# A change to a kernel

A Trainium2 kernel in raw Bass for eight cores. Each change is traced through the code before it is run; then its result is given, and at the end why.

## The inputs

From the reference program:

~~~python
kernel_name = 'mk_adj_resnorm_d4_adj_r2_98d504'
~~~

The reference program's inputs, by name, type and shape, before any split over the cores:

~~~text
x: float32 [2048, 512]
adj: float32 [2048, 2048]
L1_gnn_rel_pair_index: int32 [10000, 2]
L1_gnn_Wq: float32 [512, 512]
L1_gnn_bq: float32 [512]
L1_gnn_Wk: float32 [512, 512]
L1_gnn_bk: float32 [512]
L2_gnn_adj_scaling_factor: float32 []
L2_gnn_weight: float32 [512, 512]
L2_gnn_wgt_alpha: float32 []
L2_gnn_act_alpha: float32 []
L2_gnn_act_alpha2: float32 []
L3_gnn_W_q: float32 [512, 512]
L3_gnn_b_q: float32 [512]
L3_gnn_W_k: float32 [512, 512]
L3_gnn_b_k: float32 [512]
L3_gnn_W_v: float32 [512, 512]
L3_gnn_b_v: float32 [512]
~~~

## The kernel

This version passes the check below. Parts that the changes do not touch are left out, as marked.

~~~python
from contextlib import ExitStack
import numpy as np
import concourse.bass as bass
import concourse.mybir as mybir
FP32 = mybir.dt.float32
FP16 = mybir.dt.float16
INT32 = mybir.dt.int32
ALU = mybir.AluOpType
ACT = mybir.ActivationFunctionType
AX = mybir.AxisListType
CORES = 8
P = 128
N = 2048
D = 512
T = N // P
# ... lines 16 to 18 left out
HT = HALF // P
# ... lines 20 to 30 left out
MAGIC = 12582912.0
ACT_STEPS = 15.0
WGT_STEPS = 7.0
ARENA = 79872
SLOTS = 3
MISS = 1e-11
LONE = 0.005
FAR = 4096.0
BATCH, BATCHES = 7, 2
ROUNDS = 2
TRIED = ((8, 2), (9, 3))
WARM_UP = 17
RESIDENT = 7
FILLERS = (((7, 0, 1, 0), (7, 1, 2, 1), (7, 2, 3, 2), (7, 3, 4, 3)),
           ((8, 0, 2, 4), (8, 2, 4, 5), (8, 4, 6, 6), (8, 6, 8, 7)),
# ... lines 46 to 52 stand in the diff
CHOICE_AT = 11
Q_AT = 2
T_AT = 3
SCORES_AT = (5, 6)
def ds(i, n):
    return bass.ds(i, n)
def wait_apart(eng, semaphore, n, waited):
    eng.wait_ge(semaphore, n)
    eng.sem_inc(waited, 1)
def convolve(pe, mem, m, b, tiles):
    for k in tiles:
        for h in range(2):
            w = mem.big[:, ds(m, 1), (h * T + k) * P:(h * T + k + 1) * P].rearrange("p a b -> p (a b)")
# ... lines 66 to 68 left out
def load_weights(eng, mem, a):
    for v, n in zip(mem.raw, ("W_q", "W_k", "W_vT")):
        eng.dma_start(v, a[n].rearrange("(k p) d -> p k d", p=P)).then_inc(mem.sem("weights_in"), 16)
def weights_high(act, mem, loaded):
    act.wait_ge(mem.sem("weights_in"), loaded)
    for v, pair in zip(mem.raw, mem.weight_pairs):
        act.activation(pair[:, 0], v, ACT.Copy, scale=S64).then_inc(mem.sem("weights_high"), 1)
def weights_low(dve, mem, pairs_before):
    for i, (v, pair) in enumerate(zip(mem.raw, mem.weight_pairs)):
# ... lines 78 to 86 left out
        self.psum = ctx.enter_context(nc.psum_tensor("psum", [P, 8, 512], FP32))
# ... lines 88 to 125 left out
def structured(nc, mem, a, x2_dram, rows_dram, out, flag, out_stored, CT, CHUNKS):
    mem.at = mem.at_first
# ... lines 128 to 132 left out
    psum, ident, carve, col = mem.psum, mem.ident, mem.carve, mem.col
    def S(name):
        return mem.sem(f"slots{CT}_{name}")
# ... lines 136 to 141 left out
    part_sum = [pair_b[:, 8 + n].rearrange("p h d -> p (h d)").bitcast(FP32) for n in range(len(FILLERS))]
    fillers = {job[0][0]: (n, job[-1][2]) for n, job in enumerate(FILLERS)}
# ... lines 144 to 147 left out
    wraw = pair_b[:, T - K4:T].rearrange("p k h d -> p (k h d)").bitcast(FP32).rearrange("p (k d) -> p k d", d=D)
# ... lines 149 to 151 left out
    wq8 = carve(73728, [K4, D], FP16)
# ... lines 153 to 173 left out
    after = pair_b.rearrange("p k h d -> p (k h d)")
# ... lines 175 to 199 left out
    wstats, wmv, wmean, wvar, wscale, wtmp = col(24), col(2), col(), col(), col(), [col() for _ in range(4)]
# ... lines 201 to 228 left out
    def bank(s):
        if s < 0:
            return RESIDENT
# ... lines 232 to 234 left out
    def bank_free(s):
        if s >= THIRD:
            m = s - THIRD
            return ("h_made", T - 1 + m) if m < 2 else ("h3_made", m - 1)
        if s < 0:
            return "part_sum", len(FILLERS)
        if s < SECOND + 3:
            users = [b for b in range(HT)] + [bank(n) for n in range(SECOND)]
            until = HT + s if s < SECOND else T
            return "w_made", max(n + 1 for n in range(until) if users[n] == bank(s))
        return "h_made", s - 3 - SECOND + 1
    def b_turned(t, k):
        return B[:, k, t * P:(t + 1) * P] if t < OWN else bT[t % 2][:, k, :]
    z_bank = (4, 5)
    UNITS = [(i, c) for i in range(OWN) for c in range(CHUNKS - 1)] + [(i, CHUNKS - 1) for i in range(OWN)]
# ... lines 250 to 255 stand in the diff
            sp.dma_start(a_diag, a["diag"]).then_inc(S("diag_in"), 16)
            for n in range(LOADS):
                if n >= SLOTS:
                    for name, value in slot_free(n - SLOTS):
                        sp.wait_ge(S(name), value)
                arrived = S(f"rows_in{n % SLOTS}")
                if n < T:
                    sp.dma_start(stage[n % SLOTS], a["adj"][n * P:(n + 1) * P, :]).then_inc(arrived, 16)
                    sp.dma_start(x[:, n, :], a["x"][n * P:(n + 1) * P, :]).then_inc(arrived, 16)
                else:
                    i, plain = divmod(n - CHECK, 2)
                    if plain:
                        sp.dma_start(plain_slot(i), a["adj"][i * P:(i + 1) * P, i * P:N]).then_inc(arrived, 16)
# ... lines 269 to 272 left out
                if n == SLOTS:
                    sp.wait_ge(S("r_turned"), 1)
                    sp.dma_start(rows_dram[0].rearrange("o (k p) -> (o k) p", p=P), r_turned)\
                        .then_inc(S("r_stored"), 16)
                if n == T - 1:
                    sp.wait_ge(S("r_stored"), 16)
                    sp.dma_start(r_row, rows_dram[0].to_broadcast([P, N])).then_inc(S("r_row"), 16)
                if n == CHECK + 1:
                    sp.dma_start(wraw, a["L2_w"].rearrange("(k p) d -> p k d", p=P)).then_inc(S("w_in"), 16)
            sp.wait_ge(S("miss"), T)
            sp.dma_start(raw3, a["W_k"].rearrange("(k p) d -> p k d", p=P)).then_inc(S("raw3_in"), 16)
            sp.wait_ge(S("w3_low"), 2)
            sp.dma_start(raw3, a["W_qT"].rearrange("(k p) d -> p k d", p=P)).then_inc(S("raw3_in"), 16)
            sp.wait_ge(S("d_turned"), 1)
            d_dram = rows_dram[1][:, 0:CT * P]
            sp.dma_start(d_dram.rearrange("o (k p) -> (o k) p", p=P), d_turned).then_inc(S("d_stored"), 16)
            sp.wait_ge(S("d_stored"), 16)
            sp.dma_start(d_row, d_dram.to_broadcast([P, CT * P])).then_inc(S("d_row"), 16)
            sp.wait_ge(S("w_made"), T)
            sp.wait_ge(S("v2_low"), T)
            sp.dma_start(b_q, a["b_q"]).then_inc(S("biases_in"), 16)
            sp.dma_start(b_k, a["b_k"]).then_inc(S("biases_in"), 16)
            sp.wait_ge(S("p3_done"), OWN)
# ... lines 296 to 301 stand in the diff
        @block.gpsimd
        def _(pool):
            step = [0]
            def chained(ins):
                step[0] += 1
                ins.then_inc(S("pool_chain"), 1)
                pool.wait_ge(S("pool_chain"), step[0])
            pool.memset(mem.minus_half, -0.5).then_inc(S("setup"), 1)
            pool.memset(ident[:], 0.0).then_inc(S("setup"), 1)
            pool.memset(mem.mean_matrix[:], 1.0 / P).then_inc(S("setup"), 1)
            pool.wait_ge(S("setup"), 3)
            pool.affine_select(out=ident[:], in_=ident[:], compare_op=ALU.not_equal, fill=1.0, base=0,
# ... lines 314 to 361 left out
                    .then_inc(S("gathered"), 16)
            def x2_again(t):
                if t >= CT:
                    return
                pool.indirect_dma_start(x[:, t, :], None, x2_dram,
                                        bass.IndirectOffsetOnAxis(ap=node_of[:, t - OWN:t - OWN + 1], axis=0))\
                    .then_inc(S(f"x2_in{t}"), 16)
            pool.wait_ge(S("node_of"), 1)
            pool.wait_ge(S("h_made"), T)
            gather(OWN)
            gather(OWN + 1)
            for b in range(2):
# ... lines 374 to 379 stand in the diff
                pool.wait_ge(S("rstd"), T + m + 1)
                gather(m + OWN + 2)
                x2_again(m + OWN + 1)
        @block.scalar
        def _(act):
            def summed(k):
                act.wait_ge(S(f"rows_in{k % SLOTS}"), landed(k))
                if k >= 2:
                    act.wait_ge(S("row_sum"), k - 1)
                act.activation(unread[k % 2], stage[k % SLOTS], ACT.Copy, accum_out=row_sum[:, k:k + 1])\
                    .then_inc(S("row_sum"), 1)
            def v1_high(k):
                act.wait_ge(S("dz"), k + 1)
                act.activation(v1[:, k, 0, :], x[:, k, :], ACT.Copy, scale=dz[:, k:k + 1]).then_inc(S("v1_high"), 1)
            def v2_high(i):
                act.wait_ge(S("w_made"), i + 1)
                if i == T - K4:
                    act.wait_ge(S("wq8"), 1)
                act.activation(v2[:, i, 0, :], hbuf[i % 2], ACT.Copy, scale=alpha[:, i:i + 1])\
                    .then_inc(S("v2_high"), 1)
            def squared(i):
                part = plain_slot(i)
                act.wait_ge(S("rho"), i + 1)
                act.activation(part, part, ACT.Square, bias=mem.minus_half).then_inc(S("squared"), 1)
                act.wait_ge(S("squared"), i + 1)
                act.activation(part, part, ACT.Square, bias=minus_quarter, accum_out=miss[:, i:i + 1])\
                    .then_inc(S("miss"), 1)
            act.wait_ge(S("setup"), 4)
# ... lines 408 to 427 stand in the diff
                    act.wait_ge(S("sup_psum"), m - 1)
                act.activation(qT[m % 2], mem.bank16(4 + m % 2)[:, 0:K4, :], ACT.Copy).then_inc(S("qT_made"), 1)
            def support(m):
                act.wait_ge(S("sup_psum"), m + 1)
                if m >= 1:
                    act.wait_ge(S("v3_low"), m)
                act.activation(sbuf, psum[:, 6 + m % 2, :], ACT.Relu, scale=c_sup).then_inc(S("s_a"), 1)
            def v3_high(m):
                act.wait_ge(S("s_c"), m + 1)
                act.activation(v3[:, m, 0, :], sbuf, ACT.Copy, scale=d64[:, m:m + 1]).then_inc(S("v3_high"), 1)
            def weight_high(n, half):
                act.wait_ge(S("raw3_in"), 16 * (n + 1))
                part = slice(2 * half, 2 * half + 2)
                act.activation((wk, wq)[n][:, 0, part], raw3[:, part], ACT.Copy, scale=S64).then_inc(S("w3_high"), 1)
            def x2_store(m):
                act.wait_ge(S("x2_made"), m + 1)
                act.dma_start(x2_dram[m * P:(m + 1) * P, :], x[:, m, :] if m < OWN else hbuf[m % 2])\
                    .then_inc(S(f"x2_stored{m % 2}"), 16)
            act.wait_ge(S("constants"), 1)
            for m in range(T):
                if m:
                    x2_store(m - 1)
                if m >= 2:
# ... lines 451 to 458 stand in the diff
                    if m == at:
                        weight_high(*part)
            qT_out(T - 2)
            support(T - 2)
            x2_store(T - 1)
            v3_high(T - 2)
            qT_out(T - 1)
            support(T - 1)
            v3_high(T - 1)
            def turned(t, n):
                if t >= CT:
                    return
# ... lines 471 to 476 left out
                act.activation(bT[t % 2][:, part, :], mem.bank16(6 + n), ACT.Copy).then_inc(S("b_turned"), 1)
            def x3_high(m):
                act.wait_ge(S("x3_made"), m + 1)
                act.activation(x3[:, m, 0, :], h3buf[m % 2], ACT.Copy).then_inc(S("x3_high"), 1)
            def xT_out(m):
                act.wait_ge(S("xT_psum"), m + 1)
                act.activation(xT[:, :, m * P:(m + 1) * P], mem.bank16(3), ACT.Copy).then_inc(S("xT_made"), 1)
            def high_of(pair, made, high, n):
                act.wait_ge(S(made), n + 1)
                act.activation(pair[:, 0, n, :], tmp[n % 2], ACT.Copy).then_inc(S(high), 1)
            for n in range(ROUNDS):
                turned(OWN, n)
            def numerators(n):
# ... lines 490 to 496 left out
                act.activation(p_pair[i][:, 0, c * CHUNK:(c + 1) * CHUNK], part, ACT.Copy).then_inc(S("p_high"), 1)
            x3_high(0)
            for m in range(OWN, CT):
# ... lines 500 to 518 left out
                if m == CT - 1:
                    act.wait_ge(S("wv_in"), 16)
                    act.activation(wv[:, 0], wv_raw, ACT.Copy, scale=S64).then_inc(S("wv_high"), 1)
                    act.wait_ge(S("bv_in"), 16)
                    act.activation(bv[:, 0, :], bv_raw, ACT.Copy, scale=S64).then_inc(S("bv_high"), 1)
# ... lines 524 to 526 left out
                numerators(n)
            act.wait_ge(S("below"), 1)
            act.activation(weight, below, ACT.Exp, scale=1.0 / ZS).then_inc(S("weight"), 1)
            def attended_early(i):
                act.wait_ge(S("pv_early"), i + 1)
                act.wait_ge(S("scales"), 1)
                act.activation(att[i], psum[:, 6 + i, :], ACT.Copy, scale=early_scale[:, i:i + 1])\
                    .then_inc(S("att_early"), 1)
            def att_high(i):
                act.wait_ge(S("att"), i + 1)
                act.activation(att_pair[i][:, 0, :], att[i], ACT.Copy).then_inc(S("att_high"), 1)
            def attT_out(i, h):
                n = 2 * i + h
# ... lines 540 to 545 stand in the diff
                att_high(i)
                attT_out(i, 0)
                attT_out(i, 1)
        @block.vector
        def _(dve):
            step = [0]
            def chained(ins):
                step[0] += 1
                ins.then_inc(S("dve_chain"), 1)
                dve.wait_ge(S("dve_chain"), step[0])
            def b_rows(k):
                dve.wait_ge(S(f"rows_in{k % SLOTS}"), landed(k))
                if k:
                    dve.tensor_scalar(B[:, k, 0:k * P], stage[k % SLOTS][:, 0:k * P], 0.0, None, ALU.not_equal)
                dve.tensor_scalar(B[:, k, k * P:N], stage[k % SLOTS][:, k * P:N], 0.0, 0.0, ALU.not_equal, ALU.add,
                                  accum_out=count[:, k:k + 1]).then_inc(S("B_made"), 1)
            def v1_low(k):
# ... lines 563 to 568 stand in the diff
                if i >= 2:
                    dve.wait_ge(S("v2_low"), i - 1)
                b = i if i < HT else bank(i - HT)
                if i in fillers:
                    n, end = fillers[i]
                    dve.wait_ge(S("part_sum"), n + 1)
                    dve.tensor_tensor(part_sum[n], part_sum[n], psum[:, b, :], ALU.add).then_inc(S("part_all"), 1)
                    dve.wait_ge(S("part_all"), n + 1)
                dve.scalar_tensor_tensor(w, x[:, i, :], beta[:, i:i + 1], part_sum[n] if i in fillers else psum[:, b, :],
                                         ALU.mult, ALU.add).then_inc(S("w_made"), 1)
            def v2_low(i):
                dve.wait_ge(S("v2_high"), i + 1)
                dve.scalar_tensor_tensor(v2[:, i, 1, :], hbuf[i % 2], alpha[:, i:i + 1], v2[:, i, 0, :],
                                         ALU.mult, ALU.subtract).then_inc(S("v2_low"), 1)
            act_alpha, wgt_alpha, act_alpha2, adj_scale = (mem.scal[:, i:i + 1] for i in range(4))
            def weight_mean():
                dve.wait_ge(S("w_in"), 16)
                for k in range(K4):
                    last = dve.bn_stats(wstats[:, 6 * k:6 * k + 6], wraw[:, k, :])
                chained(last)
                dve.bn_aggr(wmv, wstats).then_inc(S("w_part_mean"), 1)
                dve.wait_ge(S("w_part_mean"), 1)
            def weight_deviation():
                dve.wait_ge(S("w_mean"), 1)
                chained(dve.tensor_copy(wmean, psum[:, 3, 0:1]))
                chained(dve.tensor_tensor(wtmp[0], wmv[:, 0:1], wmean, ALU.subtract))
                chained(dve.tensor_tensor(wtmp[1], wtmp[0], wtmp[0], ALU.mult))
                dve.tensor_tensor(wtmp[3], wtmp[1], wmv[:, 1:2], ALU.add).then_inc(S("w_part_var"), 1)
            def weight_steps():
                dve.wait_ge(S("w_pvar"), 1)
                dve.tensor_scalar(wvar, psum[:, 3, 1:2], D * D / (D * D - 1.0), None, ALU.mult).then_inc(S("w_var"), 1)
# ... lines 600 to 609 stand in the diff
                chained(dve.tensor_scalar(r_steps, r_act, ACT_STEPS, None, ALU.mult))
                chained(dve.reciprocal(wtmp[1], act_alpha2))
                chained(dve.tensor_scalar(wtmp[0], act_alpha, 1.0 / ACT_STEPS, 1.0 / WGT_STEPS, ALU.mult, ALU.mult))
                chained(dve.tensor_tensor(wtmp[2], wtmp[0], wgt_alpha, ALU.mult))
                chained(dve.tensor_tensor(c_sup, wtmp[2], wtmp[1], ALU.mult))
                chained(dve.reciprocal(wtmp[0], adj_scale))
                chained(dve.tensor_tensor(wtmp[1], wtmp[0], adj_scale, ALU.mult))
                chained(dve.tensor_tensor(wtmp[2], wtmp[1], act_alpha2, ALU.mult))
                chained(dve.tensor_scalar(mem.f_out, wtmp[2], 1.0 / (ACT_STEPS * S64 * S64), None, ALU.mult))
            def out_scales():
                dve.wait_ge(S("u_scales"), 1)
                dve.tensor_scalar(f_col, d64, mem.f_out, None, ALU.mult).then_inc(S("constants"), 1)
                dve.wait_ge(S("constants"), 1)
            def symmetric(i):
                for n in (CHECK + 2 * i, CHECK + 2 * i + 1):
                    dve.wait_ge(S(f"rows_in{n % SLOTS}"), landed(n))
                dve.scalar_tensor_tensor(turned_slot(i), turned_slot(i), 1.0, plain_slot(i), ALU.mult, ALU.not_equal,
                                         accum_out=asym[:, i:i + 1]).then_inc(S("asym"), 1)
            def scaled(i):
                if i == 0:
                    dve.wait_ge(S("r_row"), 16)
                dve.scalar_tensor_tensor(plain_slot(i), plain_slot(i), r[:, i:i + 1], r_row[:, i * P:N], ALU.mult,
                                         ALU.mult, accum_out=rho_sum[:, i:i + 1]).then_inc(S("rho"), 1)
            dve.wait_ge(S("setup"), 4)
            dve.tensor_copy(ident_f, ident[:]).then_inc(S("ident_f"), 1)
            b_rows(0)
            dve.wait_ge(S("r_psum"), 1)
            dve.tensor_copy(r_turned, psum[0:T, HT - 1, 0:P]).then_inc(S("r_turned"), 1)
            v1_low(0)
            for k in range(1, T):
                b_rows(k)
# ... lines 641 to 646 stand in the diff
                first_out(i)
                v2_low(i - 1)
            v2_low(HT - 1)
            out_scales()
# ... lines 651 to 665 stand in the diff
                dve.bn_aggr(mv, stats).then_inc(S("aggr"), 1)
            def summed_up(m):
                h = hbuf[m % 2]
                dve.wait_ge(S("p2_done"), m + 1)
                if m >= OWN + 2:
                    dve.wait_ge(S(f"x2_stored{m % 2}"), 16 * (m // 2))
                dve.scalar_tensor_tensor(h, psum[:, bank(SECOND + m), :], y_scale[:, m:m + 1], x[:, m, :], ALU.mult,
                                         ALU.add).then_inc(S("h_made"), 1)
                moments(h, "h_made", m)
            def quantised(m):
                x2 = x[:, m, :] if m < OWN else hbuf[m % 2]
                dve.wait_ge(S("rstd"), m + 1)
                dve.tensor_scalar(x2, hbuf[m % 2], mv[:, 0:1], g, ALU.subtract, ALU.mult)\
# ... lines 679 to 683 left out
                dve.tensor_scalar(q16[m % 2], qbuf, MAGIC, MAGIC, ALU.add, ALU.subtract).then_inc(S("q16"), 1)
            def support(m):
                dve.wait_ge(S("s_a"), m + 1)
                chained(dve.tensor_scalar(sbuf, sbuf, 1.0, ACT_STEPS, ALU.min, ALU.mult))
                dve.tensor_scalar(sbuf, sbuf, MAGIC, MAGIC, ALU.add, ALU.subtract).then_inc(S("s_c"), 1)
# ... lines 689 to 755 left out
            def compared(t):
                if t >= CT:
                    return
                dve.wait_ge(S("gathered"), 16 * (t - OWN + 1))
                if t >= OWN + 2:
                    dve.wait_ge(S("bT_psum"), ROUNDS * (t - OWN - 1))
                dve.tensor_scalar(b_slots[t % 2], gathered, 0.0, None, ALU.not_equal).then_inc(S("b_slots"), 1)
            def weight_low(n, half):
                dve.wait_ge(S("w3_high"), 2 * n + half + 1)
                pair, part = (wk, wq)[n], slice(2 * half, 2 * half + 2)
                dve.scalar_tensor_tensor(pair[:, 1, part].rearrange("p a b -> p (a b)"),
                                         raw3[:, part].rearrange("p a b -> p (a b)"), S64,
                                         pair[:, 0, part].rearrange("p a b -> p (a b)"), ALU.mult, ALU.subtract)\
# ... lines 769 to 783 stand in the diff
                if m == CHOICE_AT + 1:
                    placed()
                if 0 <= m - CHOICE_AT - 1 < BATCHES:
                    choice(m - CHOICE_AT - 1)
                if m == CHOICE_AT + BATCHES + 1:
                    slot_scales()
                if m == CHOICE_AT + BATCHES + 2:
                    d_row_out()
                for part, at in zip(WEIGHT_PARTS, WEIGHTS_AT):
                    if m == at + 1:
                        weight_low(*part)
            support(T - 2)
# ... lines 796 to 965 left out
                dve.wait_ge(S("att"), i + 1)
                dve.wait_ge(S("att_high"), i + 1)
                dve.tensor_tensor(att_pair[i][:, 1, :], att[i], att_pair[i][:, 0, :], ALU.subtract)\
                    .then_inc(S("att_low"), 1)
            def finished(i):
                dve.wait_ge(S("values"), i + 1)
                dve.wait_ge(S("own_x3"), i + 1)
                dve.wait_ge(S("att_low"), i + 1)
                dve.scalar_tensor_tensor(att[i], psum[:, 6 + i, :], 0.0, h3buf[i], ALU.max, ALU.add)\
                    .then_inc(S("h4_made"), 1)
                dve.wait_ge(S("h4_made"), i + 1)
                chained(dve.bn_stats(stats, att[i]))
# ... lines 978 to 983 stand in the diff
            chained(dve.tensor_scalar(top_good, top, 0.9 * ZS * MASKED, None, ALU.is_gt))
            chained(dve.tensor_tensor(good_all, top_good[:, 0:1], top_good[:, 1:2], ALU.mult))
            dve.tensor_tensor(good_all, good_all, good_rows, ALU.mult).then_inc(S("good"), 1)
            attended(1)
            own_x3(1)
            att_low(1)
            finished(0)
            dve.wait_ge(S("good_sum"), 1)
            dve.tensor_scalar(flag[0:1, 0:1], psum[0:1, 2, 0:1], T - 0.5 / P, None, ALU.is_lt).then_inc(S("flag"), 1)
            finished(1)
        @block.tensor
        def _(pe):
# ... lines 996 to 1000 left out
            def filler(n, i, first, end, till):
                if first == 0:
                    pe.wait_ge(*((S("part_sum"), n) if n else (S("r_turned"), 1)))
                for k in range(first, end):
                    for h in range(2):
                        last = pe.matmul(psum[:, RESIDENT, :], B[:, k, i * P:(i + 1) * P], v1[:, k, h, :],
                                         start=(k == 0 and h == 0), stop=(k == till - 1 and h == 1),
                                         skip_group_check=True)
                if end == till:
                    last.then_inc(S("part_psum"), 1)
            for k in range(T):
                pe.wait_ge(S("v1_low"), k + 1)
                for j in range(RESIDENT):
# ... lines 1014 to 1019 left out
                for n, job in enumerate(FILLERS):
                    for i, first, end, at in job:
                        if at == k:
                            filler(n, i, first, end, job[-1][2])
            def product(s, i, v, ready, tiles, done, first=0):
                if tiles[0] == first:
                    name, value = bank_free(s)
                    pe.wait_ge(S(name), value)
                for k in tiles:
                    if ready:
                        pe.wait_ge(S(ready), k + 1)
                    for h in range(2):
                        last = pe.matmul(psum[:, bank(s), :], B[:, k, i * P:(i + 1) * P], v[:, k, h, :],
                                         start=(k == first and h == 0), stop=(k == T - 1 and h == 1),
                                         skip_group_check=True)
                if tiles[-1] == T - 1:
                    last.then_inc(S(done), 1)
            ALL, FIRST, LAST = range(T), range(T // 2), range(T // 2, T)
# ... lines 1038 to 1049 stand in the diff
            def turn_q(m):
                pe.wait_ge(S("q16"), m + 1)
                if m >= 2:
                    pe.wait_ge(S("qT_made"), m - 1)
                for k in range(K4):
                    last = pe.transpose(mem.bank16(4 + m % 2)[:, k, :], q16[m % 2][:, k * P:(k + 1) * P], ident[:])
                last.then_inc(S("qT_psum"), 1)
            def support(m):
                pe.wait_ge(S("qT_made"), m + 1)
                if m >= 2:
                    pe.wait_ge(S("s_a"), m - 1)
                for k in range(K4):
                    last = pe.matmul(psum[:, 6 + m % 2, :], qT[m % 2][:, k, :], wq8[:, k, :], start=(k == 0),
# ... lines 1063 to 1091 left out
            pe.wait_ge(S("wq8"), 1)
# ... lines 1093 to 1275 left out
                    last = pe.transpose(mem.bank16(attT_bank[2 * i + h])[:, k, :], att_pair[i][:, h, k * P:(k + 1) * P],
                                        ident[:])
                last.then_inc(S("attT_psum"), 1)
            def values(i, parts):
                if parts[0] == (0, 0):
                    for h in range(2):
                        pe.matmul(psum[:, 6 + i, :], ones[0:1, :], bv[:, h, :], start=(h == 0), stop=False,
                                  skip_group_check=True)
                for part, other in parts:
                    pe.wait_ge(S("attT"), 2 * i + part + 1)
                    for k in range(K4):
                        last = pe.matmul(psum[:, 6 + i, :], attT[i][:, part * K4 + k, :], wv[:, other, k, :],
# ... lines 1288 to 1293 stand in the diff
            turn_attended(0, 1)
            values(0, PARTS[:2])
            turn_attended(1, 0)
            values(0, PARTS[2:])
            turn_attended(1, 1)
            pe.wait_ge(S("good"), 1)
            pe.wait_ge(S("pT_made"), len(UNITS))
# ... lines 1301 to 1306 stand in the diff
    rows = [carve(32768 + 8192 * b, [2, HALF], FP32) for b in range(2)]
    rows0 = [carve(8192 * b, [2, HALF], FP32) for b in range(4)]
    rows2 = rows + [rows0[1], rows0[3]]
    rows2_in = ["rows_in0", "rows_in1", "rows0_in1", "rows0_in3"]
    mpair = [carve(49152 + 4096 * b, [2, HALF], FP16) for b in range(2)]
    zpair = [carve(57344 + 2048 * b, [2, D], FP16) for b in range(2)]
    xbuf = [carve(61440 + 2048 * b, [D], FP32) for b in range(2)]
    wq8 = carve(65536, [K4, D], FP16)
    wraw = carve(69632, [K4, D], FP32)
    hbuf = carve(57344, [D], FP32)
    x1buf = [carve(69632 + 2048 * b, [D], FP32) for b in range(2)]
    col = mem.col
# ... lines 1319 to 1322 left out
    wstats, wmv, wmean, wvar, wscale, wtmp = col(24), col(2), col(), col(), col(), [col() for _ in range(4)]
# ... lines 1324 to 1335 left out
    with nc.Block() as block:
        @block.sync
        def _(sp):
# ... lines 1339 to 1366 left out
            sp.dma_start(wraw, a["L2_w"].rearrange("(k p) d -> p k d", p=P)).then_inc(S("w_in"), 16)
# ... lines 1368 to 1422 left out
        def _(act):
            def m_high(k, b, src, n):
                act.wait_ge(S("m_sum"), n)
                act.wait_ge(S("m_free"), n)
                act.activation(mpair[b][:, 0, :], src[:, 0, :], ACT.Copy, scale=S64).then_inc(S("m_high"), 1)
            def z_high(k, b, n, xn):
                act.wait_ge(S(f"x_in{b}"), xn)
                act.wait_ge(S("m_free"), n)
                act.activation(zpair[b][:, 0, :], xbuf[b], ACT.Copy, scale=dz[:, ds(k, 1)]).then_inc(S("z_high"), 1)
            def rows_first(k, b4):
                c, b = ds(k, 1), b4 % 2
                act.wait_ge(S(f"rows_in{b}"), (k - b) * 16 + 32)
                act.activation(rows[b][:, 1, :], rows[b][:, 1, :], ACT.Copy, scale=SUMS, accum_out=sum_t[:, c])
                act.activation(rows[b][:, 0, :], rows[b][:, 0, :], ACT.Copy, scale=SUMS,
                               accum_out=sum_a[:, c]).then_inc(S("sums_at"), 1)
                act.wait_ge(S(f"rows0_in{b4}"), (k - b4) * 8 + 32)
                act.activation(regions(0, 0, k), blocks(rows0[b4][:, 1, :]), ACT.Copy, scale=S64).then_inc(S("t_high"), 1)
# ... lines 1440 to 1450 left out
            def u_high(half):
                def one(j):
# ... lines 1453 to 1456 left out
                    act.activation(u[:, 0, HT * half + j, :], psum[:, j, :], ACT.Copy,
# ... lines 1458 to 1461 left out
            def t_high(k, b4):
                act.wait_ge(S(rows2_in[b4]), rows2_count(k, b4))
                act.activation(regions(0, 1, k), blocks(rows2[b4][:, 1, :]), ACT.Copy, scale=S64).then_inc(S("t_high"), 1)
# ... lines 1465 to 1481 left out
        def _(dve):
# ... lines 1483 to 1488 left out
            def chained(ins):
                step[0] += 1
                ins.then_inc(S("w_chain"), 1)
                dve.wait_ge(S("w_chain"), step[0])
            act_alpha, wgt_alpha, act_alpha2, adj_scale = (mem.scal[:, i:i + 1] for i in range(4))
            def quantise_weight():
                dve.wait_ge(S("scalars_in"), 16)
                dve.wait_ge(S("w_in"), 16)
                for k in range(K4):
                    last = dve.bn_stats(wstats[:, 6 * k:6 * k + 6], wraw[:, k, :])
# ... lines 1499 to 1510 left out
                chained(dve.tensor_tensor(wscale, wtmp[2], wtmp[1], ALU.mult))
                chained(dve.tensor_scalar(wraw, wraw, wmean, wscale, ALU.subtract, ALU.mult))
                chained(dve.tensor_scalar(wraw, wraw, 1.0, -1.0, ALU.min, ALU.max))
                chained(dve.tensor_scalar(wraw, wraw, WGT_STEPS, MAGIC, ALU.mult, ALU.add))
                dve.tensor_scalar(wq8, wraw, MAGIC, None, ALU.subtract).then_inc(S("wq8"), 1)
                dve.wait_ge(S("wq8"), 1)
            def constants():
                chained(dve.reciprocal(r_act, act_alpha))
                chained(dve.reciprocal(wtmp[1], act_alpha2))
                chained(dve.tensor_scalar(wtmp[0], act_alpha, 1.0 / ACT_STEPS, 1.0 / WGT_STEPS, ALU.mult, ALU.mult))
# ... lines 1521 to 1635 left out
        def _(pe):
            def sweep(half):
                def body(k, b, start=False, stop=False):
                    n = k + (T * half + 1)
                    pe.wait_ge(S("m_low"), n)
                    pe.wait_ge(S("z_low"), n)
                    for j in range(HT):
                        if start and half:
                            pe.wait_ge(S("u_low"), j + 1)
                        high, low = (mpair[b][:, h, j * P:(j + 1) * P] for h in range(2))
                        pe.matmul(psum[:, j, :], high, zpair[b][:, 0, :], start=start, stop=False)
                        pe.matmul(psum[:, j, :], high, zpair[b][:, 1, :], start=False, stop=False)
                        last = pe.matmul(psum[:, j, :], low, zpair[b][:, 0, :], start=False, stop=stop)
                        if stop and j < HT - 1:
                            last.then_inc(S("sweep_done"), 1)
                    last.then_inc(S("m_free"), 1)
                body(0, 0, start=True)
                body(1, 1)
                for k in range(2, T - 2 - 1, 2):
                    for b in range(2):
                        body(k + b, b)
                body(T - 2, 0)
                body(T - 1, 1, stop=True)
# ... lines 1659 to 1685 left out
def relation_attention(nc, mem, a, x1_dram, x2_dram, r_act, c_sup):
    big, psum, ident, S, carve = mem.big, mem.psum, mem.ident, mem.sem, mem.carve
# ... lines 1688 to 1707 left out
    wq8 = carve(65536, [K4, D], FP16)
# ... lines 1709 to 1717 left out
    with nc.Block() as block:
        @block.sync
        def _(sp):
# ... lines 1721 to 1732 left out
            for i in range(0, T):
# ... lines 1734 to 1739 left out
                sp.dma_start(x2_dram[r, :], x2buf).then_inc(S("relation_x2"), 16)
# ... lines 1741 to 1758 left out
        def _(act):
            act.wait_ge(S("turn"), 5)
            for k in range(K4):
                for b in range(2):
                    act.wait_ge(S("relation_x1T"), 2 * k + b + 1)
                    last = act.activation(x1T[:, k, HALF * b:HALF * (b + 1)],
                                          psum[:, 2 * b:2 * b + 2, :].rearrange("p a b -> p (a b)"), ACT.Copy)
# ... lines 1766 to 1768 left out
            for i in range(0, T):
# ... lines 1770 to 1773 left out
                act.activation(sharesT.rearrange("p a b -> p (a b)"),
                               psum[:, 4:8, :].rearrange("p a b -> p (a b)"), ACT.Copy).then_inc(S("turn"), 1)
                act.wait_ge(S("turn"), at(i, AFTER + 15))
                act.activation(qT, mem.bank16(2), ACT.Copy).then_inc(S("turn"), 1)
            for k in range(0, T):
                act.wait_ge(S("turn"), k * 3 + (END + 1))
                act.activation(big[:, :, ds(k * P, P)], rows.rearrange("p (a b) -> p a b", b=P), ACT.Copy,
# ... lines 1781 to 1783 left out
        def _(dve):
# ... lines 1785 to 1800 left out
            for i in range(0, T):
# ... lines 1802 to 1855 left out
                dve.tensor_scalar(qbuf, qbuf, ACT_STEPS, MAGIC, ALU.mult, ALU.add).then_inc(S("turn"), 1)
                dve.wait_ge(S("turn"), at(i, AFTER + 12))
                dve.tensor_scalar(qpair[:, 0, :], qbuf, MAGIC, None, ALU.subtract).then_inc(S("turn"), 1)
                dve.wait_ge(S("turn"), at(i, AFTER + 13))
                dve.scalar_tensor_tensor(qpair[:, 1, :], qbuf, MAGIC, qpair[:, 0, :], ALU.subtract, ALU.subtract)\
# ... lines 1861 to 1866 left out
                dve.tensor_scalar(sup[:, ds(i, 1), :].rearrange("p a b -> p (a b)"), sbuf, MAGIC, MAGIC, ALU.add,
# ... lines 1868 to 1874 left out
        def _(pe):
# ... lines 1876 to 1893 left out
            for i in range(0, T):
# ... lines 1895 to 1926 left out
                for h in range(2):
                    for k in range(K4):
                        last = pe.matmul(psum[:, 4, :], qT[:, h * K4 + k, :], wq8[:, k, :],
# ... lines 1930 to 1934 left out
def attention(nc, mem, a, x2_dram, out):
    big, psum, ident, S, carve = mem.big, mem.psum, mem.ident, mem.sem, mem.carve
# ... lines 1937 to 1954 left out
    mem.at = 15
# ... lines 1956 to 1972 left out
    with nc.Block() as block:
        @block.sync
        def _(sp):
            def load_x2(m, b):
                sp.wait_ge(S("x2_free"), m + 1)
                sp.dma_start(x2in[b], x2_dram[ds(m * P, P), :]).then_inc(S(f"x2_in{b}"), 16)
# ... lines 1979 to 2006 left out
        def _(act):
            def x_side(m, b):
                act.wait_ge(S("x3_made"), m + 1)
                act.wait_ge(S("xT_psum"), m + 1)
                act.activation(x3pair[b][:, 0, :], x3[:, ds(m, 1), :].rearrange("p a b -> p (a b)"),
                               ACT.Copy).then_inc(S("x3_high"), 1)
            x_side(0, 0)
            x_side(1, 1)
            for k in range(K4):
                act.wait_ge(S("g_psum"), k + 1)
                act.activation(g[:, 0, k, :], psum[:, 4 + k, :], ACT.Copy, scale=1.0 / S64).then_inc(S("g_high"), 1)
            act.wait_ge(S("small_psum"), 1)
            act.activation(wv[:, 0, :, :], wvt, ACT.Copy, scale=S64).then_inc(S("wv_high"), 1)
            def v_high(m):
                act.wait_ge(S("v_sum"), m + 1)
                act.activation(value(ds(m, 1), 0), v_sum, ACT.Copy, scale=S64).then_inc(S("v_high"), 1)
            def xT_out(m):
                act.wait_ge(S("xT_psum"), m + 3)
                act.activation(big[:, ds(m, 1), 0:1024].rearrange("p a (k c) -> p (a k) c", c=P),
                               mem.bank16(2), ACT.Copy).then_inc(S("xT_made"), 1)
# ... lines 2027 to 2031 left out
            def turned_out(c):
                for e in range(K4):
                    act.wait_ge(S("t_sum"), c * K4 + e + 1)
                    act.activation(tT(slice(4 * c, 4 * c + 4), 0, e),
                                   t_sum[e % 2].rearrange("p (a b) -> p a b", b=P), ACT.Copy).then_inc(S("t_high4"), 1)
# ... lines 2037 to 2041 left out
            def numerators(i, b, parts=1):
# ... lines 2043 to 2047 left out
                for h in range(parts):
                    half = slice(h * N // parts, (h + 1) * N // parts)
                    act.activation(ppair[b][:, 0, half], rows[b][:, half], ACT.Copy).then_inc(S("p_high"), 1)
            def evacuate(i, b):
                for q in range(2):
# ... lines 2053 to 2055 left out
                    act.activation(pT(b, 0, slice(8 * q, 8 * q + 8)), mem.bank16(4 + q), ACT.Copy)\
# ... lines 2057 to 2340 left out
def general(nc, mem, a, x1_dram, x2_dram, out):
    mem.at = mem.at_first
    mem.clear_sems()
    r_act, c_sup = propagation(nc, mem, a, x1_dram)
    relation_attention(nc, mem, a, x1_dram, x2_dram, r_act, c_sup)
    attention(nc, mem, a, x2_dram, out)
def unfit(nc, flag):
    return nc.values_load(flag[0:1, 0:1], skip_runtime_bounds_check_because="it is only compared with 0")
def gnn_stack(nc, a, out):
    with ExitStack() as ctx:
        mem = Memory(nc, ctx)
        x1_dram = nc.dram_tensor("x1_scratch", [N, D], FP32, kind="Internal").ap()
        x2_dram = nc.dram_tensor("x2_scratch", [N, D], FP32, kind="Internal").ap()
        rows_dram = [nc.dram_tensor(f"row_scratch{i}", [1, n], FP32, kind="Internal").ap()
# ... lines 2355 to 2362 stand in the diff
            nc.sync.wait_ge(out_stored, 2 * 16 * OWN)
# ... lines 2364 to 2369 stand in the diff
    from concourse.bass_utils import run_bass_kernel_spmd
    def column(v, n=K4):
        return np.ascontiguousarray(np.asarray(v).reshape(n, P).T)
    x, adj = np.asarray(inputs["x"]), np.asarray(inputs["adj"])
    pairs_in = np.asarray(inputs["L1_gnn_rel_pair_index"])
    padded = np.full((2, ET * P), -1, pairs_in.dtype)
    padded[:, :EDGES] = pairs_in.T
    edges = np.ascontiguousarray(padded.reshape(2 * ET, P).T)
    scalars = [inputs[n] for n in ("L2_gnn_act_alpha", "L2_gnn_wgt_alpha", "L2_gnn_act_alpha2",
                                   "L2_gnn_adj_scaling_factor")]
    repeated = {
        "scalars": np.tile(np.stack([np.asarray(v).reshape(()) for v in scalars]), (P, 1)),
# ... lines 2382 to 2409 left out
~~~

## The check

Each version is built for the chip and then run in the instruction-level simulator with its race detector on. The run must end, and the outputs must be finite and agree with the reference within bounds. A version can fail by a data race, a semaphore race, a deadlock, NaN or inf, wrong values, a read of memory that it has not written, or a refusal by the build. The simulator fills memory that was never written with NaN and refuses most reads of bytes that still belong to an earlier tile. The race detector takes semaphore waits and drains, with what follows from them, as order. Queue order serves between TensorE's matmuls and transposes, except in the row-tile case below; on another engine it does not order a compute instruction's write after an earlier compute instruction's read, whatever the distance. It also counts as data races, when nothing orders them, two engines on one PSUM bank and 32-partition quadrant, reads included; two matmuls from different row tiles of one tiling mode into one bank and quadrant; and two Pool instructions in which different Q7 cores both read or both write the same 16 partitions, the cores being counted from each operand's start partition. A wait on an engine's compute instruction covers its earlier compute instructions. Most reads of SBUF or PSUM bytes last written under another tensor's name are refused, padding included.

## Change 1, to the kernel above

~~~diff
--- before.py
+++ after.py
@@ -46,7 +46,8 @@
            ((9, 0, 2, 8), (9, 2, 4, 9), (9, 4, 6, 10), (9, 6, 8, 11), (9, 8, 10, 12)),
            ((10, 0, 2, 13), (10, 2, 6, 14)))
 T_BANKS, CI_BANK = (4, 5), 2
-CHECKS_EARLY = 5
+CHECKS_FIRST = {10: 0, 11: 1, 13: 2, 14: 3}
+CHECKS_SECOND = [(n,) for n in range(4, 14)] + [(14, 15)]
 WEIGHTS_AT = (12, 12, 14, 14)
 WEIGHT_PARTS = ((0, 0), (0, 1), (1, 0), (1, 1))
 VERDICT_AT = 4
@@ -250,6 +251,9 @@
     EARLY = OWN * (CHUNKS - 1)
     free_first, free_last = CT % 2, (CT - 1) % 2
     pT_bank, last_pv_bank, attT_bank = (2, free_first), (free_last, 3), (4, free_first, 5, free_last)
+    jump_marks = []
+    def jump_ahead(eng):
+        jump_marks.append((eng, eng.mark_branch_hint_location()))
     with nc.Block() as block:
         @block.sync
         def _(sp):
@@ -296,6 +300,7 @@
             sp.wait_ge(S("rows_made"), OWN * OWN)
             sp.dma_start(wv_raw, a["W_vT"].rearrange("(k p) d -> p k d", p=P)).then_inc(S("wv_in"), 16)
             sp.dma_start(bv_raw, a["b_v"]).then_inc(S("bv_in"), 16)
+            jump_ahead(sp)
             for i in range(OWN):
                 sp.wait_ge(S("out_made"), i + 1)
                 sp.dma_start(out[i * P:(i + 1) * P, :], att[i]).then_inc(out_stored, 16)
@@ -374,6 +379,8 @@
                 pool.wait_ge(S(f"x2_stored{b}"), 16 * (T // 2))
             x2_again(OWN)
             for m in range(CT + OWN):
+                if m == CT:
+                    jump_ahead(pool)
                 pool.wait_ge(S("aggr"), T + m + 1)
                 chained(pool.tensor_scalar(ve, mv[:, 1:2], EPS if m < CT else S64 * S64 * EPS, None, ALU.add))
                 pool.tensor_tensor(g, ve, mem.minus_half, ALU.pow).then_inc(S("rstd"), 1)
@@ -408,20 +415,14 @@
             act.activation(quarter, mem.minus_half, ACT.Square).then_inc(S("quarter"), 1)
             act.wait_ge(S("quarter"), 1)
             act.activation(minus_quarter, quarter, ACT.Copy, scale=-1.0).then_inc(S("quarter"), 1)
-            def part_out(n):
-                act.wait_ge(S("part_psum"), n + 1)
-                act.activation(part_sum[n], psum[:, RESIDENT, :], ACT.Copy).then_inc(S("part_sum"), 1)
             for k in range(T):
                 summed(k)
                 v1_high(k)
-                for n, job in enumerate(FILLERS):
-                    if job[-1][3] == k - 1:
-                        part_out(n)
             act.wait_ge(S("quarter"), 2)
             for i in range(T):
                 v2_high(i)
-                if HT < i <= HT + CHECKS_EARLY:
-                    squared(i - HT - 1)
+                if i - 1 in CHECKS_FIRST:
+                    squared(CHECKS_FIRST[i - 1])
             def qT_out(m):
                 act.wait_ge(S("qT_psum"), m + 1)
                 if m >= 2:
@@ -451,8 +452,9 @@
                     qT_out(m - 2)
                 if m >= 2:
                     support(m - 2)
-                if m and CHECKS_EARLY + m <= T:
-                    squared(CHECKS_EARLY + m - 1)
+                if 0 < m <= len(CHECKS_SECOND):
+                    for n in CHECKS_SECOND[m - 1]:
+                        squared(n)
                 if m >= 2:
                     v3_high(m - 2)
                 for part, at in zip(WEIGHT_PARTS, WEIGHTS_AT):
@@ -540,6 +542,7 @@
                 act.wait_ge(S("attT_psum"), n + 1)
                 act.activation(attT[i][:, K4 * h:K4 * (h + 1), :], mem.bank16(attT_bank[n])[:, 0:K4, :], ACT.Copy)\
                     .then_inc(S("attT"), 1)
+            jump_ahead(act)
             attended_early(0)
             attended_early(1)
             for i in range(OWN):
@@ -563,6 +566,9 @@
                 dve.wait_ge(S("v1_high"), k + 1)
                 dve.scalar_tensor_tensor(v1[:, k, 1, :], x[:, k, :], dz[:, k:k + 1], v1[:, k, 0, :],
                                          ALU.mult, ALU.subtract).then_inc(S("v1_low"), 1)
+            def part_out(n):
+                dve.wait_ge(S("part_psum"), n + 1)
+                dve.tensor_copy(part_sum[n], psum[:, RESIDENT, :]).then_inc(S("part_sum"), 1)
             def first_out(i):
                 w = hbuf[i % 2]
                 dve.wait_ge(S("p1_done"), i + 1)
@@ -600,10 +606,10 @@
                 chained(dve.reciprocal(wtmp[1], wgt_alpha))
                 dve.wait_ge(S("w_rstd"), 1)
                 chained(dve.tensor_tensor(wscale, wtmp[2], wtmp[1], ALU.mult))
+                chained(dve.tensor_scalar(wscale, wscale, WGT_STEPS, None, ALU.mult))
                 chained(dve.tensor_scalar(wraw, wraw, wmean, wscale, ALU.subtract, ALU.mult))
-                chained(dve.tensor_scalar(wraw, wraw, 1.0, -1.0, ALU.min, ALU.max))
-                chained(dve.tensor_scalar(wraw, wraw, WGT_STEPS, MAGIC, ALU.mult, ALU.add))
-                dve.tensor_scalar(wq8, wraw, MAGIC, None, ALU.subtract).then_inc(S("wq8"), 1)
+                chained(dve.tensor_scalar(wraw, wraw, WGT_STEPS, -WGT_STEPS, ALU.min, ALU.max))
+                dve.tensor_scalar(wq8, wraw, MAGIC, MAGIC, ALU.add, ALU.subtract).then_inc(S("wq8"), 1)
             def constants():
                 dve.wait_ge(S("scalars_in"), 16)
                 chained(dve.reciprocal(r_act, act_alpha))
@@ -641,6 +647,9 @@
                 v1_low(k)
                 if k == 2:
                     constants()
+                for n, job in enumerate(FILLERS):
+                    if job[-1][3] == k - 1:
+                        part_out(n)
             dve.wait_ge(S("u_scales"), 1)
             first_out(0)
             for i in range(1, HT):
@@ -651,15 +660,14 @@
             weight_mean()
             for i in range(HT, T):
                 first_out(i)
-                if i < HT + CHECKS_EARLY:
-                    symmetric(i - HT)
                 v2_low(i)
-                if i == HT:
+                if i == HT + 2:
                     weight_deviation()
-                if i == HT + 2:
+                if i == HT + 4:
                     weight_steps()
-                if i < HT + CHECKS_EARLY:
-                    scaled(i - HT)
+                if i in CHECKS_FIRST:
+                    symmetric(CHECKS_FIRST[i])
+                    scaled(CHECKS_FIRST[i])
             def moments(buf, made, n):
                 dve.wait_ge(S(made), n + 1)
                 chained(dve.bn_stats(stats, buf))
@@ -769,15 +777,16 @@
                     .then_inc(S("w3_low"), 1)
             for m in range(T):
                 summed_up(m)
-                if CHECKS_EARLY + m < T:
-                    symmetric(CHECKS_EARLY + m)
+                checks = CHECKS_SECOND[m] if m < len(CHECKS_SECOND) else ()
+                for n in checks:
+                    symmetric(n)
                 if m >= 2:
                     support(m - 2)
                 quantised(m)
                 if m >= 2:
                     v3_low(m - 2)
-                if CHECKS_EARLY + m < T:
-                    scaled(CHECKS_EARLY + m)
+                for n in checks:
+                    scaled(n)
                 if m == CHOICE_AT:
                     d_in_parts()
                     nearness()
@@ -978,6 +987,7 @@
                 dve.bn_aggr(mv, stats).then_inc(S("aggr"), 1)
                 dve.wait_ge(S("rstd"), T + CT + i + 1)
                 dve.tensor_scalar(att[i], att[i], mv[:, 0:1], g, ALU.subtract, ALU.mult).then_inc(S("out_made"), 1)
+            jump_ahead(dve)
             attended(0)
             own_x3(0)
             att_low(0)
@@ -1038,12 +1048,12 @@
             for i in range(RESIDENT, T):
                 first = fillers[i][1] if i in fillers else 0
                 product(i - HT, i, v1, None, range(first, T), "p1_done", first)
-                if i == HT + 1:
+                if i == HT + 2:
                     pe.wait_ge(S("w_part_mean"), 1)
                     pe.wait_ge(S("w_made"), HT)
                     pe.matmul(psum[:, 3, 0:1], mem.mean_matrix[:], wmv[:, 0:1], start=True, stop=True)\
                         .then_inc(S("w_mean"), 1)
-                if i == HT + 2:
+                if i == HT + 3:
                     pe.wait_ge(S("w_part_var"), 1)
                     pe.matmul(psum[:, 3, 1:2], mem.mean_matrix[:], wtmp[3], start=True, stop=True)\
                         .then_inc(S("w_pvar"), 1)
@@ -1288,6 +1298,7 @@
                                          start=False, stop=((part, k) == (1, K4 - 1)), skip_group_check=True)
                 if part == 1:
                     last.then_inc(S("values"), 1)
+            jump_ahead(pe)
             pe.wait_ge(S("wv_low"), 1)
             pe.wait_ge(S("bv_low"), 1)
             turn_attended(0, 0)
@@ -1301,6 +1312,7 @@
             pe.matmul(psum[0:1, 2, 0:1], good_all, mem.mean_matrix[:, 0:1], start=True, stop=True)\
                 .then_inc(S("good_sum"), 1)
             values(1, PARTS)
+    return jump_marks
 def propagation(nc, mem, a, x1_dram):
     big, psum, ident, S, carve = mem.big, mem.psum, mem.ident, mem.sem, mem.carve
     u = carve(0, [2, T, D], FP16)
@@ -2355,8 +2367,11 @@
                      for i, n in enumerate((N, TRIED[-1][0] * P))]
         flag = ctx.enter_context(nc.sbuf_tensor("flag", [1, 1], INT32))
         out_stored = nc.alloc_semaphore(name="out_stored")
-        structured(nc, mem, a, x2_dram, rows_dram, out, flag, out_stored, *TRIED[0])
-        with nc.If(unfit(nc, flag) > 0):
+        jump_marks = structured(nc, mem, a, x2_dram, rows_dram, out, flag, out_stored, *TRIED[0])
+        bad = unfit(nc, flag)
+        for eng, mark in jump_marks:
+            eng.br_cond(bad > 0, "another_try", "all_done").branch_hint(mark)
+        with nc.body("another_try"):
             nc.sync.wait_ge(out_stored, 16 * OWN)
             mem.clear_sems()
             structured(nc, mem, a, x2_dram, rows_dram, out, flag, out_stored, *TRIED[1])
@@ -2364,6 +2379,8 @@
             with nc.If(unfit(nc, flag) > 0):
                 general(nc, mem, a, x1_dram, x2_dram, out)
             nc.all_engine_barrier()
+            nc.br("all_done")
+        nc.switch_bb("all_done")
         nc.sync.wait_ge(out_stored, 16 * OWN)
 def kernel(**inputs):
     import concourse.bacc as bacc
~~~

### Trace

1. The diff, hunk by hunk.
 - Constants: `CHECKS_EARLY` becomes `CHECKS_FIRST` (keys 10, 11, 13, 14) and `CHECKS_SECOND` (11 tuples).
 - `jump_ahead` and `jump_marks`, called once on each of SP, Pool, ACT, DVE and PE; `structured` returns the list.
 - ACT: `part_out` leaves; the `squared` calls move in the `v2_high` loop and in the `m` loop.
 - DVE: `part_out` arrives (PSUM bank `RESIDENT` = 7, `part_sum[n]`, semaphores `part_psum` and `part_sum`).
 - `weight_steps`: `wscale` times 7, then clip to ±7, then the MAGIC rounding in one instruction to `wq8`.
 - DVE loop `range(HT, T)`: `weight_deviation` moves from `HT` to `HT + 2`, `weight_steps` from `HT + 2` to `HT + 4`; the checks follow.
 - DVE `m` loop: `symmetric` and `scaled` go by tuples.
 - PE: the two statistics matmuls move one product later.
 - `gnn_stack`: the outer `nc.If` becomes `br_cond` per engine, a body and two blocks.

2. Constants first. `rows` are carved every 8192 bytes as `[2, HALF]` FP32, so HALF = 1024 and HT = `HALF // P` = 8. T = 16. `wstats` is `col(24)` with 6 columns per k, so K4 = 4. Hence T − K4 = 12, HT + 2 = 10 and HT + 4 = 12.

3. `part_out` on DVE. The last `at` values of the jobs are 3, 7, 12 and 14, so the copies come after `v1_low(4)`, `v1_low(8)`, `v1_low(13)` and `v1_low(15)`. Could DVE wait for a matmul that needs a later `v1_low`? For n = 0 the last filler piece is issued in PE's trip k = 3, which needs `v1_low` ≥ 4; DVE has already issued five. For n = 3 the piece is in trip 14, needing 15; DVE has issued 16. In the other direction, PE's filler 1 starts at k = 4 with `wait_ge(part_sum, 1)`, and that copy needs only `part_psum` ≥ 1. No cycle.

4. Bank 7 between PE and DVE: the copy waits on `part_psum`, and the next job's first matmul waits on `part_sum`. Job 0 waits on `r_turned`, which covers DVE's earlier read of `psum[0:T, HT - 1, 0:P]`. The later `product` for s < 0 waits on `part_sum` ≥ 4. The Trainium skill's PSUM page says two engines on one bank and quadrant collide, reads included; these waits keep them apart. `first_out` also waits `part_sum` ≥ n + 1 before the in-place add. Closed.

5. Weight arithmetic: the old form clips to ±1, multiplies by 7 and rounds through MAGIC; the new form clips 7x to ±7 and rounds through MAGIC. Apart from one rounding of the product these agree, and the fused add and subtract has the form already used for `q16`. Each step before it is `chained`. Values stay plausible.

6. PE's statistics. The mean matmul after product 10 waits on `w_part_mean`, produced by `weight_mean()` before the DVE loop. The variance matmul after product 11 waits on `w_part_var`, incremented in `weight_deviation` at DVE trip 10. That trip needs `w_mean` and `p1_done` ≥ 11, both available from product 10 and its following matmul. No cycle here.

7. The quantised weight. ACT's `v2_high(i)` has `if i == T - K4: act.wait_ge(S("wq8"), 1)`, so trip 12 waits for `wq8`. That wait protects `wraw`, which lies in `pair_b[:, T - K4:T]`. The printed increment of this semaphore is the last instruction of `weight_steps`. Does DVE issue it in time? The new loop body reads `first_out(i)`, then `v2_low(i)`, then `if i == HT + 4: weight_steps()`.
 - Trip 8: `first_out(8)`, then `v2_low(8)` waits `v2_high` ≥ 9; ACT's `v2_high(8)` needs `w_made` ≥ 9. Passes.
 - Trip 10: the same, then `weight_deviation`, then check 0.
 - Trip 11: `v2_low(11)` waits `v2_high` ≥ 12; ACT's `v2_high(11)` needs only `w_made` ≥ 12. Passes, then check 1.
 - Trip 12: `first_out(12)` brings `w_made` to 13. Then `v2_low(12)` executes `dve.wait_ge(S("v2_high"), 13)`. ACT's `v2_high(12)` has `w_made` ≥ 13 but stops at `wq8` ≥ 1. `weight_steps` stands behind the DVE's wait.

8. Is anything able to release this? `v2_high` rises only in `v2_high(i)` on ACT, and number 13 is the blocked one. `wq8` under the `slots8_` name comes from `weight_steps`; `propagation` increments another name from another function that runs only in the last fallback. In the old order `weight_steps` ran at trip 10, two trips ahead of ACT's wait. In the new one DVE waits for ACT and ACT for DVE, on every schedule. PE then stops at later products or at `wait_ge(S("wq8"), 1)`.

9. The checks otherwise. ACT's trip 11 runs `squared(0)`, after DVE's `scaled(0)` in trip 10; keys 13 and 14 give ACT trips 14 and 15. In the second phase, tuple (14, 15) at m = 10 runs two `symmetric` calls before two `scaled` calls with three load slots. Load CHECK + 31 takes the slot of CHECK + 28, the turned half of check 14, which the first `symmetric` reads. CHECK + 30 takes the slot of plain 13, which ACT's `squared(13)` reads at m = 10. `slot_free` is not printed, so its exact waits are not settled; a cycle is not shown there.

10. Branching: all five engines are marked and get `br_cond` on `bad > 0`; the body ends in `nc.br("all_done")`. Nothing printed says how hints act. Nothing printed makes the build refuse it.

11. Weighing: the `part_sum` move and the weight arithmetic close. The mutual wait between `v2_low(12)` on DVE and `v2_high(12)` on ACT is certain and sits in the always-run first try, before any output. The forecast is a hang; a build refusal over the branch calls is the small remainder.

Verdict before the run: it deadlocks (chance of passing: 3 in 100).

### Result

The version deadlocked.

~~~text
DeadlockException: Deadlock detected!
simulate(): machine quiescent with 23 timeline(s) still parked — deadlock:
  core 0 I-1225: parked on SemWait { wait: SyncWait { sync_type: semaphore, id: 153, ant_name: Some("slots8_v2_high"), wait_mode: sem_ge_imm, wait_value: Some(13), wait_reg: None }, receive_overhead_ns: 7 }
  core 0 I-133: parked on SemWait { wait: SyncWait { sync_type: semaphore, id: 113, ant_name: Some("slots8_miss"), wait_mode: sem_ge_imm, wait_value: Some(2), wait_reg: None }, receive_overhead_ns: 0 }
  core 0 I-2600: parked on SemWait { wait: SyncWait { sync_type: semaphore, id: 155, ant_name: Some("slots8_wq8"), wait_mode: sem_ge_imm, wait_value: Some(1), wait_reg: None }, receive_overhead_ns: 12 }
  core 0 I-353: parked on SemWait { wait: SyncWait { sync_type: semaphore, id: 133, ant_name: Some("slots8_w_var"), wait_mode: sem_ge_imm, wait_value: Some(1), wait_reg: None }, receive_overhead_ns: 35 }
  core 0 I-652: parked on SemWait { wait: SyncWait { sync_type: semaphore, id: 155, ant_name: Some("slots8_wq8"), wait_mode: sem_ge_imm, wait_value: Some(1), wait_reg: None }, receive_overhead_ns: 8 }
[cut]
~~~

## Trying a fix

Steps 7 and 8 found this: I-1225 is `v2_low(12)` waiting for `slots8_v2_high` 13, while `slots8_wq8` 1 holds ACT and PE and `slots8_w_var` 1 also waits behind the DVE. `weight_steps` must precede `v2_low(12)`; trip 12 can keep it.

~~~diff
--- before.py
+++ after.py
@@ -661,9 +661,9 @@
             for i in range(HT, T):
                 first_out(i)
+                if i == HT + 4:
+                    weight_steps()
                 v2_low(i)
                 if i == HT + 2:
                     weight_deviation()
-                if i == HT + 4:
-                    weight_steps()
                 if i in CHECKS_FIRST:
                     symmetric(CHECKS_FIRST[i])
~~~

At trip 12 `weight_steps` needs `w_pvar`, which follows product 11 and the deviation of trip 10, so neither PE nor ACT has to pass `wq8` first. After it `v2_high` reaches 13 and `v2_low(12)` goes on; the check at key 13 follows. No count or buffer changes. The risks that the hang hid are the left-out `slot_free` waits around tuple (14, 15), the memory under `part_sum`, and the branch blocks after `flag`. Chance of passing: 80 in 100.

The patched version passed the check.

The run confirms that `weight_steps()` ahead of `v2_low(12)` frees the mutual wait; the patched version was not run on a chip. The patch cures the fault and keeps the change's trip 12 for `weight_steps`. It gives up nothing, since with ACT's wait for `wq8` in place `v2_low(12)` could never run before `weight_steps`. That I-652 and I-2600 are ACT and PE is a likely reading, since the message names no engines.

## Why change 1 failed

The rule comes from the code: one engine works through its waits in program order, so a wait is never met when its producer first waits for work that is queued behind that same wait.

Before the change `weight_steps` ran at `HT + 2`, trip 10, ahead of ACT's wait. That wait stays, so `wraw` is still guarded. A chip would stop too (not run): the Trainium skill's hang page names unsatisfiable semaphore waits as a cause.

The trace in hindsight. Steps 7 and 8 decided it, and they hold. Step 9 left a doubt because `slot_free` is not printed, and step 10 left the branch calls open. The patched version keeps both: it built and passed in the simulator, which shows no cycle in the waits of the first try there. Whether the check's inputs ever take the branch to `another_try` is not shown, so the pass does not prove that path. `miss` ≥ 2 in the message follows from the blocked ACT, which runs `squared(1)` after `v2_high(12)`, and is not a second fault.

To carry over. When a block that increments a semaphore is moved to a later loop trip, find the trip in which another engine waits for it, and check that the block still precedes, on its own engine, every wait that can be met, directly or through a third engine, only by what this other engine does after its own wait.
